# A change to a kernel

A Trainium2 kernel in raw Bass. Each change is traced through the code before it is run; then its result is given, and at the end why.

## The inputs

From the reference program:

~~~python
kernel_name = 'mk_adj_preln_d2_adj_r2_6ce142'
_drawn_inputs = setup_inputs
def setup_inputs(seed: int=0):
    np.random.seed(seed)
    _w = jnp.asarray
    def _rec_inputs():
        import jax
        import jax.numpy as jnp
        _gk = jax.random.key(seed)
        x = -0.0002928 + 1 * jax.random.normal(jax.random.fold_in(_gk, 1), (4096, 256), jnp.float32)
        _w = (1.0 + jnp.arange(4096, dtype=jnp.float32)) ** (-0.5)
        _w = _w / _w.mean()
        _pij = jnp.clip(0.000488281 * _w[:, None] * _w[None, :], 0.0, 1.0)
        _a = jax.random.uniform(jax.random.fold_in(_gk, 2), (4096, 4096)) < _pij
        _af = _a.astype(jnp.float32)
        adj = _af
        return (x, adj)
    x, adj = _rec_inputs()
    def _L0_gnn_setup():
        import jax, jax.numpy as jnp
        import numpy as np
        N = 4096
        D_IN = 256
        HEADS = 8
        DPH = 256 // HEADS
        EDGE_P = 0.01
        key = jax.random.key(seed)
        k1, k2, k3 = jax.random.split(key, 3)
        H = jax.random.normal(k1, (N, D_IN), dtype=jnp.float32)
        adj = (jax.random.uniform(k2, (N, N)) < EDGE_P).astype(jnp.float32)
        limit = float(np.sqrt(6.0 / (D_IN + DPH)))
        W = jax.random.uniform(k3, (HEADS, D_IN, DPH), jnp.float32, -limit, limit)
        b = jnp.zeros((HEADS, DPH), jnp.float32)
        return {'H': H, 'adj': adj, 'W': W, 'b': b}
    _L0_gnn_all = _L0_gnn_setup()
    _L0_gnn_in = {k: v for k, v in _L0_gnn_all.items() if k in ('W', 'b')}
    del _L0_gnn_all
    def _L1_gnn_setup():
        import jax, jax.numpy as jnp
        import numpy as np
        N = 4096
        DIN = 256
        DOUT = 256
        key = jax.random.key(seed)
        k1, k2, k3 = jax.random.split(key, 3)
        H_in = jax.random.normal(k1, (N, DIN), dtype=jnp.float32)
        u = jax.random.uniform(k2, (N, N), dtype=jnp.float32)
        upper = (u < 0.005).astype(jnp.float32)
        upper = jnp.triu(upper, k=1)
        A = upper + upper.T
        limit = np.sqrt(6.0 / (DIN + DOUT)).astype(np.float32)
        W = jax.random.uniform(k3, (DIN, DOUT), dtype=jnp.float32, minval=-limit, maxval=limit)
        return {'H_in': H_in, 'A': A, 'W': W}
    _L1_gnn_all = _L1_gnn_setup()
    _L1_gnn_in = {k: v for k, v in _L1_gnn_all.items() if k in ('W',)}
    del _L1_gnn_all
    return {'x': x, 'adj': adj, 'L0_gnn_W': _L0_gnn_in['W'], 'L0_gnn_b': _L0_gnn_in['b'], 'L1_gnn_W': _L1_gnn_in['W']}
def setup_inputs(seed=0):
    import zlib
    import numpy as np
    out = dict(_drawn_inputs(seed))
    spreads = {'L0_gnn_b': (0.0, 0.1)}
    factors = {}
    for name, (base, spread) in spreads.items():
        noise = np.random.default_rng([zlib.crc32(name.encode()), seed]).standard_normal(out[name].shape)
        drawn = base * np.exp(spread * noise) if base else spread * noise
        out[name] = jnp.asarray(drawn.astype(out[name].dtype))
    for name, factor in factors.items():
        out[name] = (out[name] * factor).astype(out[name].dtype)
    return out
~~~

## The kernel

This version passes the check below. Parts that the changes do not touch are left out, as marked.

~~~python
from contextlib import ExitStack
import numpy as np
import concourse.bass as bass
from concourse import mybir
from concourse.alu_op_type import AluOpType as ALU
DT = mybir.dt
ACT = mybir.ActivationFunctionType
P = 128
N = 4096
D = 256
BLOCKS = N // P
# ... lines 12 to 22 stand in the diff
CHECKS0 = KEPT * GROUPS
# ... lines 24 to 39 stand in the diff
    return ALL0 + (c != 0) * GROUPS + g
class Chain:
    def __init__(self, engine, sem):
        self.engine, self.sem, self.base, self.count = engine, sem, 0, 0
# ... lines 44 to 51 left out
def build(nc, x_in, adj_in, w0_in, w1_in, b_in, out):
    with ExitStack() as ctx:
        def sb(name, shape, dt):
            return ctx.enter_context(nc.sbuf_tensor(name, shape, dt))
        def sem(name):
            return ctx.enter_context(nc.semaphore(name))
        kept = sb("kept", [P, KEPT * GROUPS * GROUP], DT.float8e5)
        ring = sb("ring", [P, RING * GROUP], DT.float8e5)
# ... lines 60 to 67 stand in the diff
        bad = sb("bad", [P, ALL0], DT.float32)
        byte_sum = sb("byte_sum", [P, 2, GROUP // 2], DT.uint16)
        edge_sum = sb("edge_sum", [P, 2, CHUNK], DT.bfloat16)
        per_edge = sb("per_edge", [P, 1], DT.bfloat16)
        eye = sb("eye", [P, P], DT.float32)
        eye8 = sb("eye8", [P, P], DT.float8e5)
        bn = sb("bn", [P, BATCH, 6], DT.float32)
        mean_twice = sb("mean_twice", [P, 2, BATCH], DT.float32)
        mean_diff = sb("mean_diff", [P, BATCH], DT.float32)
        m2_sum = sb("m2_sum", [P, BATCH], DT.float32)
        radicand = sb("radicand", [P, 2, CHUNKS, 2 * BATCH], DT.float32)
        root = sb("root", [P, 2, CHUNKS, 2 * BATCH], DT.float32)
        inv = sb("inv", [P, 2, CHUNKS, 2 * BATCH], DT.float32)
        newton = sb("newton", [P, 2 * BATCH], DT.float32)
        norm_scale = sb("norm_scale", [P, 2, BLOCKS], DT.float32)
        norm_bias = sb("norm_bias", [P, 2, BLOCKS], DT.float32)
# ... lines 84 to 95 stand in the diff
        ring32 = ring[:].bitcast(DT.uint32)
        eye32 = eye8[:].bitcast(DT.uint32)
        kept_f32 = kept[:].bitcast(DT.float32)
        taken = 0
        def take(*shape):
            nonlocal taken
            size = int(np.prod(shape))
            part = kept_f32[:, taken:taken + size]
# ... lines 104 to 109 stand in the diff
        gen_radicands, gen_root, gen_inv, gen_newton = (take(2 * BLOCKS) for _ in range(4))
        gen_mean_twice, gen_mean_diff, gen_m2_sum, gen_scale, gen_bias = (take(BLOCKS) for _ in range(5))
        x_loaded = [sem(f"x_loaded{b}") for b in range(CHUNKS)]
        staged = [sem(f"staged{s}") for s in range(STAGES)]
        w_loaded = sem("w_loaded")
        bias_loaded = sem("bias_loaded")
        cast_done = sem("cast_done")
        check_done = sem("check_done")
# ... lines 118 to 124 stand in the diff
        radicand_ready = sem("radicand_ready")
        root_ready = sem("root_ready")
# ... lines 127 to 136 left out
        out_ready = sem("out_ready")
# ... lines 138 to 142 left out
        flag_ready = sem("flag_ready")
        gen_x_loaded = sem("gen_x_loaded")
        gen_w_loaded = sem("gen_w_loaded")
# ... lines 146 to 152 left out
        gen_evacuated = sem("gen_evacuated")
# ... lines 154 to 158 left out
        def tile8(c, g):
# ... lines 160 to 162 left out
            s = g % RING
            return ring[:, s * GROUP:(s + 1) * GROUP]
        def any_bad(engine):
            engine.wait_ge(flag_ready, 1)
            return engine.value_load(flag[0:1, 0:1], min_val=0, max_val=N * N) > 0
        @block.sync
        def _(sp):
            def load(c, g, n, casts, checks=None):
                s = n % STAGES
                if casts is not None:
                    sp.wait_ge(cast_done, casts)
                if checks is not None:
                    sp.nop(nofuse=True)
                    sp.wait_ge(check_done, checks)
                src = adj_in[c, :, g * GROUP:(g + 1) * GROUP] if isinstance(c, int) else \
                    adj_in[bass.ds(c, 1), :, g * GROUP:(g + 1) * GROUP].rearrange("a p f -> (a p) f")
                sp.dma_start(stage[:, s, :], src).then_inc(staged[s], 16)
            def load_x(b):
                sp.dma_start(xs[:, b * BATCH:(b + 1) * BATCH, :],
# ... lines 182 to 188 stand in the diff
            load_x(0)
            load_x(1)
            for n in range(2 * GROUPS):
# ... lines 192 to 194 left out
                if n == 3:
                    sp.dma_start(bias[:], b_in.partition_broadcast(P)).then_inc(bias_loaded, 16)
                if n == 15:
                    load_w(w0_in)
# ... lines 199 to 201 left out
            with sp.Fori(3, KEPT_LAST + 1) as c:
# ... lines 203 to 207 left out
            for c in (0, CHUNKS - 1):
                for g in range(GROUPS):
                    n = load_index(1, c, g)
                    load(c, g, n, n - STAGES + 1, max(CHECKS0, CHECKS0 + n - ALL0 - STAGES + 1))
                    if c == 0 and g == 6:
                        sp.wait_ge(w_product, CHUNKS * BATCH)
                        load_w(w1_in)
            for half in range(2):
                first = (CHUNKS - 1) * BATCH + half * BATCH // 2
                sp.wait_ge(out_ready, CHUNKS + half)
                sp.dma_start(out[:, first * D:(first + BATCH // 2) * D],
                             xs[:, first:first + BATCH // 2, :].rearrange("p j d -> p (j d)")).then_inc(last_stored, 16)
            sp.wait_ge(last_stored, 32)
# ... lines 221 to 231 stand in the diff
                                sp.wait_ge(gen_rows, c + (layer * CHUNKS + GEN_FIRST))
                            else:
                                sp.wait_ge(gen_used, c * GROUPS + (layer * ALL0 + g - 1))
                                if layer == 0:
                                    sp.nop(nofuse=True)
                                    sp.wait_ge(gen_added, c * GEN_ADDS + (2 * g - 1))
                            sp.nop(nofuse=True)
                            sp.dma_start(stage[:, g % 2, :], adj_in[bass.ds(c, 1), :, g * GROUP:(g + 1) * GROUP]
                                         .rearrange("a p f -> (a p) f")).then_inc(gen_tile[g % 2], 16)
        @block.tensor
        def _(pe):
            def w_products(layer, c, j):
                def degrees():
                    pe.wait_ge(edge_sums, c + 1)
                    for i in range(BATCH):
# ... lines 247 to 253 stand in the diff
                    pe.wait_ge(degrees_read, c)
                if j == 2 and isinstance(layer, int):
                    if layer == 0:
                        degrees()
# ... lines 258 to 268 stand in the diff
                    pe.wait_ge(half_split_ready, 1)
                    with pe.If(layer == 1):
# ... lines 271 to 280 left out
                for i in range(GROUP_BLOCKS):
                    m = g * GROUP_BLOCKS + i
# ... lines 283 to 289 stand in the diff
            pe.wait_ge(consts, 4)
            with pe.Fori(0, 2) as layer:
# ... lines 292 to 311 stand in the diff
            with pe.If(any_bad(pe)):
                with pe.Fori(0, 2) as layer:
                    pe.wait_ge(gen_h_ready, layer + 1)
                    pe.nop(nofuse=True)
                    with pe.Fori(0, CHUNKS) as c:
                        pe.wait_ge(gen_evacuated, layer * (2 * CHUNKS) + c * 2 + GEN_FIRST)
                        for g in range(GROUPS):
                            pe.wait_ge(gen_tile[g % 2], layer * (ALL0 * 8) + c * (GROUPS * 8) + (g // 2 + 1) * 16)
# ... lines 320 to 326 stand in the diff
                            if g == 0:
# ... lines 328 to 334 stand in the diff
                        pe.wait_ge(gen_w_loaded, layer * 16 + 16)
                        pe.wait_ge(gen_rows, layer * CHUNKS + c + GEN_FIRST)
                        with pe.If(layer == 0):
                            pe.wait_ge(gen_added, c * GEN_ADDS + GEN_ADDS)
                            for j in range(BATCH):
                                nc.tensor.matmul(ps_gen_degrees[:, j:j + 1], gen_sums[:, j * P:(j + 1) * P], ones[:],
# ... lines 341 to 347 stand in the diff
        def _(act):
            act.wait_ge(consts, 2)
            act.activation(eye8[:], eye[:], ACT.Copy, scale=A_UNIT, saturate=False).then_inc(diag_added, 1)
            def cast(layer, c, g):
# ... lines 352 to 361 stand in the diff
                                     saturate=False).then_inc(cast_done, 1)
            def square_roots(layer, b):
                k = 4 if layer == 0 else 8
                act.wait_ge(radicand_ready, layer * CHUNKS + b + 1)
                nc.scalar.activation(root[:, layer, b, 0:k], radicand[:, layer, b, 0:k], ACT.Sqrt
                                     ).then_inc(root_ready, 1)
            def normalise(layer, b):
# ... lines 369 to 371 left out
                if layer == 0 and b == 0:
                    for half in range(2):
                        pair = slice(2 * half, 2 * half + 2)
                        for j in (2 * half, 2 * half + 1):
                            last = nc.scalar.activation(hfull[:, 0, j, :], xs[:, j, :], ACT.Relu,
                                                        bias=norm_bias[:, 0, j:j + 1], scale=norm_scale[:, 0, j:j + 1])
                        h_sem, high_sem = ((half_h_ready, half_high_ready), (h_ready, high_ready))[half]
                        last.then_inc(h_sem, 1)
                        act.wait_ge(h_sem, 1)
                        nc.scalar.activation(hsplit[:, pair, 0, :], hfull[:, 0, pair], ACT.Copy).then_inc(high_sem, 1)
                    return
                for j in range(BATCH):
                    m = b * BATCH + j
                    last = nc.scalar.activation(hfull[:, b % 2, j, :], xs[:, m, :], ACT.Relu,
                                                bias=norm_bias[:, layer, m:m + 1], scale=norm_scale[:, layer, m:m + 1])
                last.then_inc(h_ready, 1)
                if layer == 1:
                    act.wait_ge(pe_groups, (CHUNKS - 1) * GROUPS + 2 * b + 2)
# ... lines 390 to 403 stand in the diff
            square_roots(0, 1)
            for b in range(CHUNKS):
                for g in (2 * b, 2 * b + 1):
                    if g > 0:
                        cast(0, 0, g)
                    cast(0, 1, g)
                if b + 2 < CHUNKS:
# ... lines 411 to 437 stand in the diff
                    normalise(1, (g - 10) // 2)
            cast(1, 0, 0)
# ... lines 440 to 449 stand in the diff
            cast(1, 0, 6)
            square_roots(1, CHUNKS - 1)
# ... lines 452 to 464 stand in the diff
                act.nop(nofuse=True).then_inc(gen_evacuated, GEN_FIRST)
                for layer in range(2):
# ... lines 467 to 469 left out
                    with act.Fori(0, CHUNKS) as c:
# ... lines 471 to 474 left out
                        else:
                            with act.If(c > 0):
# ... lines 477 to 483 stand in the diff
            def statistics(layer, b):
                turn = b % 2 if layer == 0 else 0
# ... lines 486 to 489 left out
                for j in range(BATCH):
                    chain.step(nc.vector.bn_stats(bn[:, j, :], block_of(xs, b * BATCH + j)))
                mean_even, m2_even, mean_odd, m2_odd = (bn[:, :, i] for i in (1, 2, 4, 5))
                chain.settle()
                chain.step(nc.vector.tensor_tensor(mean_twice[:, turn], mean_even, mean_odd, ALU.add))
                chain.step(nc.vector.tensor_tensor(mean_diff[:], mean_even, mean_odd, ALU.subtract))
                chain.step(nc.vector.tensor_tensor(m2_sum[:], m2_even, m2_odd, ALU.add))
                chain.settle()
                chain.step(nc.vector.scalar_tensor_tensor(out=mean_diff[:], in0=mean_diff[:], scalar=0.25,
                                                          in1=mean_diff[:], op0=ALU.mult, op1=ALU.mult))
                chain.step(nc.vector.tensor_scalar(m2_sum[:], m2_sum[:], 1.0 / D, EPS, ALU.mult, ALU.add))
                chain.settle()
                nc.vector.tensor_tensor(part_of(radicand, layer, b, 0, BATCH), m2_sum[:], mean_diff[:], ALU.add
                                        ).then_inc(radicand_ready, 1)
            def block_of(t, m):
                return t[:, m, :] if isinstance(m, int) else t[:, bass.ds(m, 1), :].rearrange("p a d -> p (a d)")
            def part_of(t, layer, b, lo, hi):
                v = t[:, layer]
                return v[:, b, lo:hi] if isinstance(b, int) else \
                    v[:, bass.ds(b, 1), lo:hi].rearrange("p a d -> p (a d)")
# ... lines 510 to 512 left out
            def scales(layer, b, between=()):
# ... lines 514 to 534 left out
                nc.vector.scalar_tensor_tensor(
                    out=four_of(norm_bias, layer, b), in0=mean_twice[:, b % 2 if layer == 0 else 0], scalar=-0.5,
                    in1=four_of(norm_scale, layer, b), op0=ALU.mult, op1=ALU.mult).then_inc(norm_ready, 1)
                for work in between:
                    work()
            def split(layer, b):
                if layer == 0 and b == 0:
                    for half, (high_sem, low_sem) in enumerate(((half_high_ready, half_split_ready),
                                                                (high_ready, split_ready))):
                        pair = slice(2 * half, 2 * half + 2)
                        dve.wait_ge(high_sem, 1)
                        nc.vector.tensor_tensor(hsplit[:, pair, 1, :], hfull[:, 0, pair], hsplit[:, pair, 0, :],
                                                ALU.subtract).then_inc(low_sem, 1)
# ... lines 548 to 550 left out
                nc.vector.tensor_tensor(low, hfull[:, b % 2], high, ALU.subtract).then_inc(split_ready, 1)
            def check(index, n, staged_count):
                s = n % STAGES
                dve.wait_ge(staged[s], staged_count)
                if not (isinstance(index, int) and index == 0):
                    dve.wait_ge(check_done, index)
# ... lines 557 to 560 left out
            def add_degrees(c, g, turn):
                dve.wait_ge(cast_done, position(c, g) + 1)
                words = GROUP // 2
                if not isinstance(c, int):
# ... lines 565 to 567 left out
                else:
                    tile = ring16[:, g % RING * words:(g % RING + 1) * words]
                total = byte_sum[:, turn]
                if g == 0:
                    if not (isinstance(c, int) and c < 2):
                        dve.wait_ge(edge_sums, c - 1)
                    nc.vector.tensor_copy(total, tile).then_inc(deg_added, 1)
                else:
                    dve.wait_ge(deg_added, position(c, g) - (isinstance(c, int) and c < 2))
                    nc.vector.tensor_tensor(total, total, tile, ALU.add).then_inc(deg_added, 1)
            def fold_degrees(c, turn):
                half = GROUP // 4
                low, high = byte_sum[:, turn, 0:half], byte_sum[:, turn, half:]
# ... lines 581 to 586 stand in the diff
                    dve.wait_ge(biased, c + 1)
                if j == 2:
                    nc.vector.tensor_scalar(part_of(radicand, 1, c, BATCH, 2 * BATCH), ps_deg, 1.0, None, ALU.add
                                            ).then_inc(degrees_read, 1)
                rows = block_of(xs, c * BATCH + j)
                nc.vector.tensor_tensor(rows, ps_w[j % 2][:, 0:D], rows, ALU.add).then_inc(w_read, 1)
                if j == BATCH - 1:
                    dve.wait_ge(radicand_ready, c + CHUNKS)
                    dve.wait_ge(norm_ready, c + CHUNKS)
# ... lines 596 to 623 stand in the diff
            dve.wait_ge(x_loaded[1], 16)
            statistics(0, 1)
            split(0, 0)
            scales(0, 1)
            for b in range(CHUNKS):
# ... lines 629 to 637 left out
                    statistics(0, b + 2)
                    scales(0, b + 2, work)
# ... lines 640 to 645 stand in the diff
                for g in range(GROUPS):
# ... lines 647 to 663 stand in the diff
            with dve.Fori(3, KEPT_LAST, 2) as c:
                chain.base, chain.count = (c - 3) * STEPS0 + before, 0
# ... lines 666 to 668 left out
            chain.base, chain.count = 0, before + (KEPT_LAST - 2) * STEPS0
            for g in range(GROUPS):
# ... lines 671 to 678 stand in the diff
                    split(1, (12, 14, 15).index(g))
            fold_degrees(CHUNKS - 1, 1)
            def check1(c, g):
                n = load_index(1, c, g)
                check(CHECKS0 + n - ALL0, n, 16 * (n // STAGES + 1))
            split(1, 3)
# ... lines 685 to 694 stand in the diff
            epilogue0(CHUNKS - 1, 3)
            split(1, 6)
            check1(0, 5)
            scales(1, CHUNKS - 1)
            check1(0, 6)
# ... lines 700 to 720 stand in the diff
                dve.wait_ge(last_stored, 32)
                dve.nop(nofuse=True).then_inc(gen_rows, GEN_FIRST)
# ... lines 723 to 725 left out
                for layer in range(2):
# ... lines 727 to 730 left out
                    with dve.Fori(0, BLOCKS) as m:
                        nc.vector.bn_stats(gen_bn[:, bass.ds(m, 1), :].rearrange("p a d -> p (a d)"), block_of(xs, m)
# ... lines 733 to 736 left out
                    steps.step(nc.vector.tensor_tensor(gen_mean_twice, mean_even, mean_odd, ALU.add))
                    steps.step(nc.vector.tensor_tensor(gen_mean_diff, mean_even, mean_odd, ALU.subtract))
                    steps.link(nc.vector.tensor_tensor(gen_m2_sum, m2_even, m2_odd, ALU.add))
                    steps.step(nc.vector.scalar_tensor_tensor(out=gen_mean_diff, in0=gen_mean_diff, scalar=0.25,
                                                              in1=gen_mean_diff, op0=ALU.mult, op1=ALU.mult))
# ... lines 742 to 752 left out
                    if layer == 0:
                        scale = gen_inv[:, 0:BLOCKS]
                    else:
                        scale = gen_scale
# ... lines 757 to 759 left out
                    with dve.Fori(0, BLOCKS) as m:
                        nc.vector.tensor_scalar(block_of(gen_h, m), block_of(xs, m), scale[:, bass.ds(m, 1)],
                                                gen_bias[:, bass.ds(m, 1)], ALU.mult, ALU.add).then_inc(gen_step, 1)
                    steps.count += BLOCKS
                    steps.settle()
                    nc.vector.tensor_scalar(gen_h[:], gen_h[:], 0.0, None, ALU.max).then_inc(gen_h_ready, 1)
                    dve.wait_ge(gen_h_ready, layer + 1)
                    with dve.Fori(0, CHUNKS) as c:
# ... lines 768 to 774 left out
                        nc.vector.tensor_scalar(gen_own, gen_h[:, bass.ds(c * BATCH, BATCH), :], float(layer), None,
                                                ALU.mult).then_inc(gen_own_ready, 1)
                        if layer == 0:
                            nc.vector.memset(gen_sums, 0.0).then_inc(gen_added, 1)
                            for g in range(GROUPS):
                                dve.wait_ge(gen_tile[g % 2], c * (GROUPS * 8) + (g // 2 + 1) * 16)
                                for i in range(GROUP_BLOCKS):
                                    dve.wait_ge(gen_added, c * GEN_ADDS + (2 * g + i + 1))
                                    nc.vector.tensor_tensor(gen_sums, gen_sums, stage[:, g % 2, i * CHUNK:(i + 1) * CHUNK],
                                                            ALU.add).then_inc(gen_added, 1)
                        dve.wait_ge(gen_product, c + (layer * CHUNKS + 1))
                        rows = [block_of(xs, c * BATCH + j) for j in range(BATCH)]
                        if layer == 0:
                            nc.vector.tensor_scalar(gen_radicands[:, bass.ds(c * BATCH + BLOCKS, BATCH)], ps_gen_degrees,
                                                    1.0, None, ALU.add).then_inc(gen_step, 1)
                            for j in range(BATCH):
                                nc.vector.tensor_tensor(rows[j], rows[j], bias[:], ALU.add).then_inc(gen_step, 1)
                            dve.wait_ge(gen_step, c * (BATCH + 1) + (steps.count + BATCH + 1))
                            for j in range(BATCH):
                                last = nc.vector.tensor_tensor(rows[j], rows[j], gen_product_bank[j], ALU.add)
                        else:
                            dve.wait_ge(gen_rows, c + (CHUNKS + GEN_FIRST))
                            for j in range(BATCH):
                                nc.vector.tensor_scalar(hfull[:, 0, j, :], gen_product_bank[j],
                                                        gen_inv[:, bass.ds(c * BATCH + (BLOCKS + j), 1)], 0.0,
                                                        ALU.mult, ALU.max).then_inc(gen_step, 1)
                            dve.wait_ge(gen_step, c * BATCH + (steps.count + BATCH))
                            for j in range(BATCH):
                                last = nc.vector.tensor_tensor(rows[j], hfull[:, 0, j, :], rows[j], ALU.add)
                        last.then_inc(gen_rows, 1)
                    steps.count += CHUNKS * (BATCH + 1 - layer)
        @block.gpsimd
        def _(pool):
# ... lines 808 to 812 left out
            pool.memset(ones[:], 1.0).then_inc(consts, 1)
            for b in range(1, CHUNKS):
                high, low = (hsplit[:, b * BATCH:(b + 1) * BATCH, i, :] for i in range(2))
                pool.wait_ge(h_ready, b + 1)
                pool.tensor_copy(high, hfull[:, b % 2]).then_inc(high_ready, 1)
                pool.wait_ge(high_ready, b + 1)
                pool.wait_ge(split_ready, b)
                pool.tensor_tensor(low, hfull[:, b % 2], high, ALU.subtract).then_inc(split_ready, 1)
            pool.wait_ge(bias_loaded, 16)
            for b in range(CHUNKS):
                rows = xs[:, b * BATCH:(b + 1) * BATCH, :]
# ... lines 824 to 828 left out
            def add_eye(words, base):
                for j in range(diagonals):
                    o = base + j * step
                    d = words[:, o:o + P // 4] if isinstance(o, int) else words[:, bass.ds(o, P // 4)]
                    last = nc.gpsimd.tensor_tensor(d, d, eye32, ALU.add)
                last.then_inc(diag_added, 1)
# ... lines 835 to 840 left out
            for b in range(CHUNKS - 1):
                pool.wait_ge(out_ready, b + 1)
                pool.dma_start(out[:, b * BATCH * D:(b + 1) * BATCH * D],
                               xs[:, b * BATCH:(b + 1) * BATCH, :].rearrange("p j d -> p (j d)")).then_inc(stored, 16)
# ... lines 845 to 847 left out
            with pool.If(any_bad(pool)):
                pool.wait_ge(gen_rows, 2 * CHUNKS + GEN_FIRST)
                pool.dma_start(out.rearrange("p (m d) -> p m d", d=D), xs[:]).then_inc(gen_stored, 16)
# ... lines 851 to 869 left out
~~~

## The check

Each version is built for the chip and then run in the instruction-level simulator with its race detector on. The run must end, and the outputs must be finite and agree with the reference within bounds. A version can fail by a data race, a semaphore race, a deadlock, NaN or inf, wrong values, a read of memory that it has not written, or a refusal by the build. The simulator fills memory that was never written with NaN and refuses most reads of bytes that still belong to an earlier tile. The race detector takes semaphore waits and drains, with what follows from them, as order. Queue order serves between TensorE's matmuls and transposes, except in the row-tile case below; on another engine it does not order a compute instruction's write after an earlier compute instruction's read, whatever the distance. It also counts as data races, when nothing orders them, two engines on one PSUM bank and 32-partition quadrant, reads included; two matmuls from different row tiles of one tiling mode into one bank and quadrant; and two Pool instructions in which different Q7 cores both read or both write the same 16 partitions, the cores being counted from each operand's start partition. A wait on an engine's compute instruction covers its earlier compute instructions. Most reads of SBUF or PSUM bytes last written under another tensor's name are refused, padding included.

## Change 1, to the kernel above

~~~diff
--- before.py
+++ after.py
@@ -12,11 +12,12 @@
 CHUNK = 512
 CHUNKS = N // CHUNK
 BATCH = CHUNK // P
+HALF = CHUNK // 2
 GROUP_BLOCKS = 2
 GROUP = GROUP_BLOCKS * CHUNK
 GROUPS = BLOCKS // GROUP_BLOCKS
 STAGES = 4
-RING = 8
+RING = 6
 KEPT_FIRST, KEPT_LAST = 1, CHUNKS - 2
 KEPT = KEPT_LAST - KEPT_FIRST + 1
 ALL0 = CHUNKS * GROUPS
@@ -24,16 +25,24 @@
 H_SCALE = 2.0 ** 11
 A_UNIT = 2.0 ** -14
 S_UNSCALE = 1.0 / (H_SCALE * A_UNIT)
-BANKS_OF = (0, 1, 2, 0, 1, 0, 1, 2)
+BANKS_OF = (0, 1, 2, 0, 2, 0, 1, 2)
 EPS = 1e-5
+HALVES, PE_BLOCKS, READS = (4, 8), (2, 3, 6, 7), (6, 7, 10, 11)
+HALVES_EARLY, PE_EARLY, READS_EARLY = ((0, 4), (8, 12)), ((1, 2, 4, 5), (9, 10, 12, 13)), ((2, 3, 6, 7), (10, 11, 14, 15))
+PE_TURN = (0, 1, 3, 4)
 BYTE_UNIT = 4.0
 GEN_FIRST = 1
 GEN_ADDS = 2 * GROUPS + 1
 STEPS0 = (BATCH + 5) + 6 + 1
 def position(c, g):
     return 2 * g + c if isinstance(c, int) and c < 2 else c * GROUPS + g
-def ring_use(layer, c, g):
-    return (2 * layer + (c != 0)) * GROUPS + g
+def ring_last(layer, c, g):
+    if g >= RING:
+        return layer, c, g - RING
+    if (layer, c) == (0, 0):
+        return None
+    before = (layer, 0) if c else (layer - 1, CHUNKS - 1)
+    return *before, max(h for h in range(GROUPS) if h % RING == g)
 def load_index(layer, c, g):
     if layer == 0:
         return position(c, g)
@@ -60,8 +69,8 @@
         stage = sb("stage", [P, STAGES, GROUP], DT.float32)
         hsplit = sb("hsplit", [P, BLOCKS, 2, D], DT.float16)
         xs = sb("xs", [P, BLOCKS, D], DT.float32)
-        w = sb("w", [P, 2, D], DT.float32)
-        st = sb("st", [P, 2, CHUNK], DT.float32)
+        w = sb("w", [P, 2, 2, D], DT.float32r)
+        st = sb("st", [P, 2, 2, HALF], DT.float32r)
         bias = sb("bias", [P, D], DT.float32)
         hfull = sb("hfull", [P, 2, BATCH, D], DT.float32)
         bad_out = sb("bad_out", [P, GROUP], DT.uint8)
@@ -84,12 +93,14 @@
         bad_row = sb("bad_row", [P, 1], DT.float32)
         ones = sb("ones", [P, 1], DT.float32)
         flag = sb("flag", [1, 1], DT.int32)
-        ps_s = [[ctx.enter_context(nc.psum_tensor(f"ps_s{a}{q}", [P, CHUNK], DT.float32)) for q in range(2)]
-                for a in range(3)]
+        ps_s = [ctx.enter_context(nc.psum_tensor(f"ps_s{a}", [P, 2, CHUNK], DT.float32)) for a in range(3)]
         ps_w = [ctx.enter_context(nc.psum_tensor(f"ps_w{j}", [P, CHUNK], DT.float32)) for j in range(2)]
         ps_deg = ps_w[0][:, D:D + BATCH]
-        gen_product_bank = [bank[:, 0:D] for bank in (ps_s[1][0], ps_s[1][1], ps_w[0], ps_w[1])]
-        ps_gen_degrees = ps_s[2][1][:, 0:BATCH]
+        gen_product_bank = [bank[:, 0:D] for bank in (ps_s[1][:, 0], ps_s[1][:, 1], ps_w[0], ps_w[1])]
+        ps_gen_degrees = ps_s[2][:, 1, 0:BATCH]
+        st32 = st[:].bitcast(DT.float32)
+        w32 = w[:].bitcast(DT.float32)
+        w_whole = edge_sum[:].rearrange("p a n -> p (a n)").bitcast(DT.float32).rearrange("p (q e) -> p q e", q=2)
         kept16 = kept[:].bitcast(DT.uint16)
         kept32 = kept[:].bitcast(DT.uint32)
         ring16 = ring[:].bitcast(DT.uint16)
@@ -104,6 +115,8 @@
             taken += size
             return part.rearrange("p (a b) -> p a b", b=shape[1]) if len(shape) == 2 else part
         gen_h = take(BLOCKS, D)
+        gen_st = take(2, CHUNK)
+        gen_w = take(2, D)
         gen_sums = take(CHUNK)
         gen_own = take(BATCH, D)
         gen_bn = take(BLOCKS, 6)
@@ -118,7 +131,10 @@
         deg_added = sem("deg_added")
         edge_sums = sem("edge_sums")
         pe_groups = sem("pe_groups")
-        s_evacuated = sem("s_evacuated")
+        w_high_ready = sem("w_high_ready")
+        w_ready = sem("w_ready")
+        st_high_ready = sem("st_high_ready")
+        st_ready = sem("st_ready")
         w_product = sem("w_product")
         w_read = sem("w_read")
         degrees_read = sem("degrees_read")
@@ -182,7 +198,7 @@
                              x_in[:, b * BATCH * D:(b + 1) * BATCH * D].rearrange("p (j d) -> p j d", d=D)
                              ).then_inc(x_loaded[b], 16)
             def load_w(w_in):
-                sp.dma_start(w[:], w_in.rearrange("(q p) e -> p q e", p=P)).then_inc(w_loaded, 16)
+                sp.dma_start(w_whole, w_in.rearrange("(q p) e -> p q e", p=P)).then_inc(w_loaded, 16)
             def free_of(n):
                 before = n - STAGES
                 return (None, None) if before < 0 else (before + 1, before // 2 + 1 if before % 2 else None)
@@ -221,11 +237,11 @@
             with sp.If(any_bad(sp)):
                 sp.wait_ge(stored, 16 * (CHUNKS - 1))
                 sp.dma_start(xs[:], x_in.rearrange("p (m d) -> p m d", d=D)).then_inc(gen_x_loaded, 16)
-                sp.dma_start(w[:], w0_in.rearrange("(q p) e -> p q e", p=P)).then_inc(gen_w_loaded, 16)
+                sp.dma_start(gen_w, w0_in.rearrange("(q p) e -> p q e", p=P)).then_inc(gen_w_loaded, 16)
                 for layer in range(2):
                     if layer == 1:
                         sp.wait_ge(gen_product, CHUNKS)
-                        sp.dma_start(w[:], w1_in.rearrange("(q p) e -> p q e", p=P)).then_inc(gen_w_loaded, 16)
+                        sp.dma_start(gen_w, w1_in.rearrange("(q p) e -> p q e", p=P)).then_inc(gen_w_loaded, 16)
                     with sp.Fori(0, CHUNKS) as c:
                         for g in range(GROUPS):
                             if g < 2:
@@ -247,7 +263,7 @@
                         nc.tensor.matmul(ps_deg[:, i:i + 1], edge_sum[:, c % 2, i * P:(i + 1) * P], per_edge[:],
                                          start=True, stop=True)
                 if j == 0:
-                    pe.wait_ge(w_loaded, layer * 16 + 16)
+                    pe.wait_ge(w_ready, layer + 1)
                 if j >= 2 or c > 0:
                     pe.wait_ge(w_read, layer * (CHUNKS * BATCH) + (c * BATCH + j - 1))
                 if j == 0 and c > 0:
@@ -258,11 +274,13 @@
                 elif j == 2:
                     with pe.If(layer == 0):
                         degrees()
+                if j % 2 == 0:
+                    pe.wait_ge(st_ready, layer * (2 * CHUNKS) + (2 * c + j // 2 + 1))
+                n = j % 2 * P
                 for q in range(2):
-                    if j == 0:
-                        pe.wait_ge(s_evacuated, layer * (2 * CHUNKS) + (2 * c + q + 1))
-                    last = nc.tensor.matmul(ps_w[j % 2][:, 0:D], st[:, q, j * P:(j + 1) * P], w[:, q, :],
-                                            start=q == 0, stop=q == 1)
+                    for a, b in ((0, 0), (0, 1), (1, 0)):
+                        last = nc.tensor.matmul(ps_w[j % 2][:, 0:D], st[:, a, q, n:n + P], w[:, b, q, :],
+                                                start=q == 0 and a == b, stop=q == 1 and a == 1)
                 last.then_inc(w_product, 1)
             def products(layer, c, g):
                 if c == 0 and g == 0:
@@ -283,7 +301,7 @@
                     for q in range(2):
                         for part in range(2):
                             last = nc.tensor.matmul(
-                                ps_s[BANKS_OF[c]][q][:], hsplit[:, m, part, q * P:(q + 1) * P],
+                                ps_s[BANKS_OF[c]][:, q, :], hsplit[:, m, part, q * P:(q + 1) * P],
                                 tile8(c, g)[:, i * CHUNK:(i + 1) * CHUNK],
                                 start=m == 0 and part == 0, stop=m == BLOCKS - 1 and part == 1)
                 last.then_inc(pe_groups, 1)
@@ -292,20 +310,20 @@
                 for g in range(GROUPS):
                     products(layer, 0, g)
                     products(layer, 1, g)
-                    if g < BATCH:
+                    if g in PE_TURN:
                         with pe.If(layer == 1):
-                            w_products(0, CHUNKS - 1, g)
+                            w_products(0, CHUNKS - 1, PE_TURN.index(g))
                 for c in range(2, CHUNKS):
                     for g in range(GROUPS):
                         products(layer, c, g)
-                        if c == 2 and 1 <= g <= BATCH:
-                            w_products(layer, 0, g - 1)
-                        if c == 2 and 7 <= g < 7 + BATCH:
-                            w_products(layer, 1, g - 7)
-                        if c > 2 and g % 2 == 1 and g // 2 < BATCH:
-                            w_products(layer, c - 1, g // 2)
+                        if c == 2 and g in PE_EARLY[0]:
+                            w_products(layer, 0, PE_EARLY[0].index(g))
+                        if c == 2 and g in PE_EARLY[1]:
+                            w_products(layer, 1, PE_EARLY[1].index(g))
+                        if c > 2 and g in PE_BLOCKS:
+                            w_products(layer, c - 1, PE_BLOCKS.index(g))
             pe.wait_ge(bad_counted, 1)
-            nc.tensor.matmul(ps_s[BANKS_OF[0]][0][0:1, 0:1], bad_row[:], ones[:], start=True, stop=True
+            nc.tensor.matmul(ps_s[BANKS_OF[0]][0:1, 0, 0:1], bad_row[:], ones[:], start=True, stop=True
                              ).then_inc(flag_summed, 1)
             for j in range(BATCH):
                 w_products(1, CHUNKS - 1, j)
@@ -320,7 +338,7 @@
                             for i in range(GROUP_BLOCKS):
                                 m = g * GROUP_BLOCKS + i
                                 for q in range(2):
-                                    last = nc.tensor.matmul(ps_s[0][q][:], gen_h[:, m, q * P:(q + 1) * P],
+                                    last = nc.tensor.matmul(ps_s[0][:, q, :], gen_h[:, m, q * P:(q + 1) * P],
                                                             stage[:, g % 2, i * CHUNK:(i + 1) * CHUNK],
                                                             start=m == 0, stop=m == BLOCKS - 1)
                             last.then_inc(gen_used, 1)
@@ -328,7 +346,7 @@
                                 pe.wait_ge(gen_own_ready, layer * CHUNKS + c + 1)
                                 for j in range(BATCH):
                                     for q in range(2):
-                                        nc.tensor.matmul(ps_s[0][q][:, j * P:(j + 1) * P],
+                                        nc.tensor.matmul(ps_s[0][:, q, j * P:(j + 1) * P],
                                                          gen_own[:, j, q * P:(q + 1) * P], eye[:],
                                                          start=False, stop=False)
                         pe.wait_ge(gen_evacuated, layer * (2 * CHUNKS) + c * 2 + (GEN_FIRST + 2))
@@ -341,7 +359,7 @@
                                                  start=True, stop=True)
                         for j in range(BATCH):
                             for q in range(2):
-                                last = nc.tensor.matmul(gen_product_bank[j], st[:, q, j * P:(j + 1) * P], w[:, q, :],
+                                last = nc.tensor.matmul(gen_product_bank[j], gen_st[:, q, j * P:(j + 1) * P], gen_w[:, q, :],
                                                         start=q == 0, stop=q == 1)
                         last.then_inc(gen_product, 1)
         @block.scalar
@@ -352,10 +370,9 @@
                 n = load_index(layer, c, g)
                 act.wait_ge(staged[n % STAGES], 16 * (n // STAGES + 1))
                 if not KEPT_FIRST <= c <= KEPT_LAST:
-                    u = ring_use(layer, c, g) - RING
-                    if u >= 0:
-                        ulayer, rest = divmod(u, 2 * GROUPS)
-                        uc, ug = (CHUNKS - 1) * (rest // GROUPS), rest % GROUPS
+                    last = ring_last(layer, c, g)
+                    if last is not None:
+                        ulayer, uc, ug = last
                         act.wait_ge(pe_groups, ulayer * ALL0 + position(uc, ug) + 1)
                         act.wait_ge(deg_added, min(ALL0, ulayer * ALL0 + position(uc, ug) + 1))
                 nc.scalar.activation(tile8(c, g), stage[:, n % STAGES, :], ACT.Copy, scale=A_UNIT,
@@ -390,14 +407,16 @@
                     act.wait_ge(h_ready, CHUNKS + b + 1)
                     nc.scalar.activation(hsplit[:, b * BATCH:(b + 1) * BATCH, 0, :], hfull[:, b % 2], ACT.Copy
                                          ).then_inc(high_ready, 1)
-            def evacuate(layer, c):
+            def split_w(layer):
+                act.wait_ge(w_loaded, layer * 16 + 16)
+                nc.scalar.activation(w[:, 0], w_whole, ACT.Copy).then_inc(w_high_ready, 1)
+            def evacuate(layer, c, half):
                 k = layer * CHUNKS + c
                 act.wait_ge(pe_groups, layer * ALL0 + position(c, GROUPS - 1) + 1)
-                if k > 0:
-                    act.wait_ge(w_product, BATCH * k)
-                for q in range(2):
-                    nc.scalar.activation(st[:, q, :], ps_s[BANKS_OF[c]][q][:], ACT.Copy, scale=S_UNSCALE
-                                         ).then_inc(s_evacuated, 1)
+                if k > 0 or half > 0:
+                    act.wait_ge(w_product, BATCH * k + 2 * half)
+                nc.scalar.activation(st[:, 0], ps_s[BANKS_OF[c]][:, :, half * HALF:(half + 1) * HALF], ACT.Copy,
+                                     scale=S_UNSCALE).then_inc(st_high_ready, 1)
             square_roots(0, 0)
             cast(0, 0, 0)
             normalise(0, 0)
@@ -411,27 +430,28 @@
                     square_roots(0, b + 2)
                 if b + 1 < CHUNKS:
                     normalise(0, b + 1)
+                if b == CHUNKS - 2:
+                    split_w(0)
             for g in range(GROUPS):
                 cast(0, 2, g)
-                if g == 0:
-                    evacuate(0, 0)
-                if g == 6:
-                    evacuate(0, 1)
-                if g == 8:
+                for before in range(2):
+                    if g in HALVES_EARLY[before]:
+                        evacuate(0, before, HALVES_EARLY[before].index(g))
+                if g == 10:
                     square_roots(1, 0)
-                if g == 14:
-                    square_roots(1, 1)
             for c in range(3, CHUNKS - 1):
                 for g in range(GROUPS):
                     cast(0, c, g)
-                    if g == 4:
-                        evacuate(0, c - 1)
+                    if c == 3 and g == 1:
+                        square_roots(1, 1)
+                    if g in HALVES:
+                        evacuate(0, c - 1, HALVES.index(g))
                     if g == 14:
                         square_roots(1, c - 1)
             for g in range(GROUPS):
                 cast(0, CHUNKS - 1, g)
-                if g == 4:
-                    evacuate(0, CHUNKS - 2)
+                if g in HALVES:
+                    evacuate(0, CHUNKS - 2, HALVES.index(g))
                 if g == 13:
                     square_roots(1, CHUNKS - 2)
                 if g in (10, 12, 14):
@@ -440,10 +460,11 @@
             normalise(1, 3)
             cast(1, 0, 1)
             normalise(1, 4)
-            evacuate(0, CHUNKS - 1)
+            evacuate(0, CHUNKS - 1, 0)
             cast(1, 0, 2)
             normalise(1, 5)
             cast(1, 0, 3)
+            evacuate(0, CHUNKS - 1, 1)
             cast(1, 0, 4)
             normalise(1, 6)
             cast(1, 0, 5)
@@ -452,13 +473,19 @@
             normalise(1, 7)
             for g in range(7, GROUPS):
                 cast(1, 0, g)
+            split_w(1)
             for g in range(RING):
                 cast(1, CHUNKS - 1, g)
-            for c in range(CHUNKS - 1):
-                evacuate(1, c)
-            for g in range(RING, GROUPS):
+            for c in range(CHUNKS - 2):
+                evacuate(1, c, 0)
+                evacuate(1, c, 1)
+            cast(1, CHUNKS - 1, RING)
+            evacuate(1, CHUNKS - 2, 0)
+            evacuate(1, CHUNKS - 2, 1)
+            for g in range(RING + 1, GROUPS):
                 cast(1, CHUNKS - 1, g)
-            evacuate(1, CHUNKS - 1)
+            evacuate(1, CHUNKS - 1, 0)
+            evacuate(1, CHUNKS - 1, 1)
             with act.If(any_bad(act)):
                 act.wait_ge(stored, 16 * (CHUNKS - 1))
                 act.wait_ge(last_stored, 32)
@@ -477,7 +504,7 @@
                                 act.wait_ge(gen_product, c)
                                 act.nop(nofuse=True)
                         for q in range(2):
-                            nc.scalar.activation(st[:, q, :], ps_s[0][q][:], ACT.Copy).then_inc(gen_evacuated, 1)
+                            nc.scalar.activation(gen_st[:, q, :], ps_s[0][:, q, :], ACT.Copy).then_inc(gen_evacuated, 1)
         @block.vector
         def _(dve):
             chain = Chain(dve, dve_step)
@@ -581,6 +608,14 @@
                 dve.wait_ge(deg_added, position(c, GROUPS - 1) + 1)
                 chain.link(nc.vector.tensor_tensor(low, low, high, ALU.add))
                 nc.vector.tensor_copy(edge_sum[:, turn], low.bitcast(DT.uint8)).then_inc(edge_sums, 1)
+            def split_w(layer):
+                dve.wait_ge(w_high_ready, layer + 1)
+                nc.vector.tensor_tensor(w[:, 1], w_whole, w32[:, 0], ALU.subtract).then_inc(w_ready, 1)
+            def split_st(layer, c, pair, half):
+                dve.wait_ge(st_high_ready, c * 2 + (layer * (2 * CHUNKS) + half + 1))
+                nc.vector.scalar_tensor_tensor(out=st[:, 1], in0=ps_s[pair][:, :, half * HALF:(half + 1) * HALF],
+                                               scalar=S_UNSCALE, in1=st32[:, 0], op0=ALU.mult, op1=ALU.subtract
+                                               ).then_inc(st_ready, 1)
             def epilogue0(c, j):
                 dve.wait_ge(w_product, c * BATCH + (j + 1))
                 if j == 0:
@@ -596,28 +631,32 @@
                     dve.wait_ge(w_read, c * BATCH + BATCH)
                     dve.nop(nofuse=True)
                     statistics(1, c)
-            def epilogue1(c):
+            def epilogue1(c, pair):
                 if not (isinstance(c, int) and c == 0):
                     dve.wait_ge(out_ready, c)
-                if isinstance(c, int) and c == CHUNKS - 1:
-                    for j in range(BATCH):
-                        dve.wait_ge(w_product, 2 * CHUNKS * BATCH - BATCH + j + 1)
-                        nc.vector.tensor_scalar(hfull[:, 0, j, :], ps_w[j % 2][:, 0:D],
-                                                part_of(inv, 1, c, BATCH + j, BATCH + j + 1), 0.0, ALU.mult, ALU.max
-                                                ).then_inc(w_read, 1)
-                        dve.wait_ge(w_read, 2 * CHUNKS * BATCH - BATCH + j + 1)
-                        rows = block_of(xs, c * BATCH + j)
-                        last = nc.vector.tensor_tensor(rows, hfull[:, 0, j, :], rows, ALU.add)
-                        if j % 2 == 1:
-                            last.then_inc(out_ready, 1)
-                    return
                 for j in range(BATCH):
+                    if j % 2 == 0:
+                        split_st(1, c, pair, j // 2)
                     dve.wait_ge(w_product, c * BATCH + (CHUNKS * BATCH + j + 1))
                     nc.vector.tensor_scalar(hfull[:, 0, j, :], ps_w[j % 2][:, 0:D], part_of(inv, 1, c, BATCH + j, BATCH + j + 1),
                                             0.0, ALU.mult, ALU.max).then_inc(w_read, 1)
                 dve.wait_ge(w_read, c * BATCH + (CHUNKS * BATCH + BATCH))
                 rows = xs[:, c * BATCH:(c + 1) * BATCH, :] if isinstance(c, int) else xs[:, bass.ds(c * BATCH, BATCH), :]
                 nc.vector.tensor_tensor(rows, hfull[:, 0], rows, ALU.add).then_inc(out_ready, 1)
+            def last_epilogue1():
+                c, done = CHUNKS - 1, (2 * CHUNKS - 1) * BATCH
+                dve.wait_ge(out_ready, c)
+                for half in range(2):
+                    split_st(1, c, BANKS_OF[c], half)
+                    for j in (2 * half, 2 * half + 1):
+                        dve.wait_ge(w_product, done + j + 1)
+                        nc.vector.tensor_scalar(hfull[:, 0, j, :], ps_w[j % 2][:, 0:D],
+                                                part_of(inv, 1, c, BATCH + j, BATCH + j + 1), 0.0, ALU.mult, ALU.max
+                                                ).then_inc(w_read, 1)
+                        dve.wait_ge(w_read, done + j + 1)
+                        rows = block_of(xs, c * BATCH + j)
+                        last = nc.vector.tensor_tensor(rows, hfull[:, 0, j, :], rows, ALU.add)
+                    last.then_inc(out_ready, 1)
             dve.wait_ge(x_loaded[0], 16)
             statistics(0, 0)
             scales(0, 0)
@@ -640,6 +679,8 @@
                 else:
                     for piece in work:
                         piece()
+            split_w(0)
+            dve.wait_ge(w_ready, 1)
             fold_degrees(0, 0)
             fold_degrees(1, 1)
             def checked_chunk(c, turn, staged_base):
@@ -647,17 +688,20 @@
                     check((c - 1) * GROUPS + g, g, staged_base + 16 * (g // STAGES + 1))
                     add_degrees(c, g, turn)
                     if isinstance(c, int) and c == 2:
-                        if 2 <= g < 2 + BATCH:
-                            epilogue0(0, g - 2)
-                        if g == 7:
+                        for before in range(2):
+                            if g in HALVES_EARLY[before]:
+                                split_st(0, before, BANKS_OF[before], HALVES_EARLY[before].index(g))
+                            if g in READS_EARLY[before]:
+                                epilogue0(before, READS_EARLY[before].index(g))
+                        if g == 12:
                             scales(1, 0)
-                        if 9 <= g < 9 + BATCH:
-                            epilogue0(1, g - 9)
                     else:
                         if g == 3:
                             scales(1, c - 2)
-                        if g % 2 == 1 and 5 <= g < 5 + 2 * BATCH:
-                            epilogue0(c - 1, (g - 5) // 2)
+                        if g in HALVES:
+                            split_st(0, c - 1, BANKS_OF[2 if turn else 3], HALVES.index(g))
+                        if g in READS:
+                            epilogue0(c - 1, READS.index(g))
                 fold_degrees(c, turn)
             checked_chunk(2, 0, 2 * 16 * GROUPS // STAGES)
             before = chain.count
@@ -671,8 +715,10 @@
                 add_degrees(CHUNKS - 1, g, 1)
                 if g == 1:
                     scales(1, CHUNKS - 3)
-                if g % 2 == 1 and 5 <= g < 5 + 2 * BATCH:
-                    epilogue0(CHUNKS - 2, (g - 5) // 2)
+                if g in HALVES:
+                    split_st(0, CHUNKS - 2, BANKS_OF[CHUNKS - 2], HALVES.index(g))
+                if g in READS:
+                    epilogue0(CHUNKS - 2, READS.index(g))
                 if g == 13:
                     scales(1, CHUNKS - 2)
                 if g in (12, 14, 15):
@@ -685,10 +731,12 @@
             check1(0, 0)
             split(1, 4)
             check1(0, 1)
+            split_st(0, CHUNKS - 1, BANKS_OF[CHUNKS - 1], 0)
+            check1(0, 2)
             epilogue0(CHUNKS - 1, 0)
-            check1(0, 2)
             epilogue0(CHUNKS - 1, 1)
             split(1, 5)
+            split_st(0, CHUNKS - 1, BANKS_OF[CHUNKS - 1], 1)
             epilogue0(CHUNKS - 1, 2)
             check1(0, 3)
             check1(0, 4)
@@ -700,21 +748,24 @@
             split(1, 7)
             for g in range(7, GROUPS):
                 check1(0, g)
+            split_w(1)
             for g in range(8):
                 check1(CHUNKS - 1, g)
-            epilogue1(0)
-            with dve.Fori(1, CHUNKS - 2) as c:
-                epilogue1(c)
+            for c in (0, 1):
+                epilogue1(c, BANKS_OF[c])
+            with dve.Fori(2, CHUNKS - 3, 2) as c:
+                epilogue1(c, BANKS_OF[2])
+                epilogue1(c + 1, BANKS_OF[3])
             for g in range(8, 12):
                 check1(CHUNKS - 1, g)
-            epilogue1(CHUNKS - 2)
+            epilogue1(CHUNKS - 2, BANKS_OF[CHUNKS - 2])
             for g in range(12, GROUPS):
                 check1(CHUNKS - 1, g)
             dve.wait_ge(check_done, ALL0)
             nc.vector.tensor_reduce(bad_row[:], bad[:], mybir.AxisListType.X, ALU.add).then_inc(bad_counted, 1)
             dve.wait_ge(flag_summed, 1)
-            nc.vector.tensor_copy(flag[:], ps_s[BANKS_OF[0]][0][0:1, 0:1]).then_inc(flag_ready, 1)
-            epilogue1(CHUNKS - 1)
+            nc.vector.tensor_copy(flag[:], ps_s[BANKS_OF[0]][0:1, 0, 0:1]).then_inc(flag_ready, 1)
+            last_epilogue1()
             with dve.If(any_bad(dve)):
                 steps = Chain(dve, gen_step)
                 dve.wait_ge(stored, 16 * (CHUNKS - 1))
~~~

### Trace

1. Hunks in order.
 - Constants: `RING` 8→6, `BANKS_OF[4]` 1→2, new half-chunk turn tables, and `ring_last` for `ring_use`.
 - Tensors: `w` and `st` become float32r with a high/low axis. `ps_s[a]` becomes one two-bank tensor. `w_whole` views `edge_sum`. `gen_st` and `gen_w` come from `kept`.
 - Semaphores: `s_evacuated` goes; `w_high_ready`, `w_ready`, `st_high_ready` and `st_ready` come.
 - SP: the W loads go to `w_whole` or `gen_w`.
 - PE: three products per `q`, new turns, `st_ready` waits per half.
 - ACT: `split_w`, `evacuate` by half, a new order at both layer ends.
 - DVE: `split_w`, `split_st`, `epilogue1(c, pair)`, `last_epilogue1`, a new order.

2. W staging. `edge_sum` is 2·512·2 = 2048 B per partition, and `w_whole` is 2·256·4 = 2048 B, so it fits exactly and under the same tensor. W0 is read by ACT and then DVE before `dve.wait_ge(w_ready, 1)`, which stands ahead of `fold_degrees(0, 0)`. W1 is loaded only after `sp.wait_ge(w_product, CHUNKS * BATCH)`, i.e. 32, when every layer-0 `degrees()` matmul has read `edge_sum`. The same count frees `w` for rewriting.

3. PSUM banks. Do ACT and DVE read one pair at once? Half 0 on DVE follows `st_high_ready`. ACT's half 1 waits for `w_product` ≥ 4k+2, which needs PE turns 0 and 1, which need `st_ready` from DVE's half 0. The next chunk's half 0 waits for 4(k+1). All are ordered, and `st` reuse is ordered by the same chain. Bank reuse: chunk 4 takes pair 2 after chunk 2, whose products stand in chunk 3 on PE; chunk 5 takes pair 0 after chunk 3; chunk 7 takes pair 2 after chunk 4; layer 1's chunk 2 follows `w_products(0, 7, ·)`. TensorE issues in order and has by then waited for `st_ready`.

4. Pairs in DVE loops. `checked_chunk` with turn 1 runs c = 3, 5 and reads chunks 2, 4, both in pair 2; turn 0 at c = 4, 6 reads chunks 3, 5, both in pair 0. The layer-1 loop `Fori(2, 5, 2)` gives 2,3 then 4,5 with pairs 2 and 0. These agree with the new table.

5. Accumulation. `start=q == 0 and a == b` is true only for (0,0) at q = 0, and the stop falls on (1,0) at q = 1: one group of six matmuls in 256 columns. `degrees()` at j = 2 precedes the group in `ps_w[0]`, and the product's start clears bits but not data, as the Trainium skill's PSUM page states. `ps_deg` therefore survives.

6. Ring of six. `ring_last(0,7,0)` gives (0,0,12), `(1,0,4)` gives (0,7,10), and `(1,7,6)` gives (1,7,0): each the true last occupant. Pool's base for the diagonal tile is left out.

7. Early chunk 2. ACT evacuates chunk 0 at g = 0, 4; DVE splits at 0, 4; PE multiplies at 1, 2, 4, 5; DVE reads at 2, 3, 6, 7. The half-1 wait `w_product` ≥ 2 needs PE at g = 2, whose tile is cast before ACT's g = 4. Chunk 1 repeats this at 8, 12. `scales(1, 0)` at 12 has its root from ACT's g = 10. `mean_twice` is read there, before `statistics(1, 1)` at 15 writes it.

8. Layer boundary. DVE's `split_st(0, 7, 0)` needs ACT's `evacuate(0, CHUNKS - 1, 0)`, after `normalise(1, 4)`; PE turns at g = 0, 1 need casts (1,0,0) and (1,0,1), which are earlier. `evacuate(0, 7, 1)` waits for 30, supplied by those turns. Turns 2 and 3 at g = 3, 4 need casts 3 and 4; cast 4's load needs only one layer-1 check. This drains.

9. Layer-1 tail, with STAGES = 4. ACT's order is casts (1,7,0..5), evacuations of chunks 0 to 5, `cast(1, CHUNKS - 1, RING)` (g = 6), `evacuate(1, CHUNKS - 2, 0)`, `evacuate(1, CHUNKS - 2, 1)`, then casts 7 to 15. DVE's order is checks 0..7, epilogues 0..5, `for g in range(8, 12): check1(CHUNKS - 1, g)`, then `epilogue1(CHUNKS - 2, ...)`. Does DVE's check of g = 11 need a cast that ACT has not reached?

10. Numbers. The load index of (1,7,11) is 128+16+11 = 155, slot 3. `check1` passes `16 * (n // STAGES + 1)` = 16·39, so `staged[3]` must hold 39 loads: indices 3, 7, ..., 155. SP issues load 155 through `load(c, g, n, n - STAGES + 1, ...)`, waiting for `cast_done` ≥ 152. Cast index 151, tile (1,7,7), makes the 152nd increment. After `cast(1, 7, 6)`, ACT has made 151. Check 10 (index 154) needs only 151 and passes; check 11 does not.

11. Can ACT reach cast 7? `evacuate(1, 6, 0)` passes. `evacuate(1, 6, 1)` has k = 14 and waits for `w_product` ≥ 4·14+2 = 58. That takes `w_products(1, 6, 0)` and `(1, 6, 1)` on PE, at chunk 7's g = 2, 3. Turn 0 waits for `st_ready` ≥ 16+12+1 = 29. Only `split_st(1, 6, pair, 0)`, inside `epilogue1(6)`, raises it from 28 to 29, and that stands after check 11 in DVE's program.

12. The cycle: DVE at check 11 waits for SP's load 155; SP waits for ACT's cast 151; ACT waits for PE's count 58; PE waits for DVE's 29th `st_ready`. Does another increment break it? The printed producers are `cast` for `cast_done`, `w_products` for `w_product`, and `split_st` for `st_ready`. Earlier, eight casts preceded the evacuations, so cast 7 was done by then; `RING` = 6 with one extra cast supplies seven. Unprinted lines in `check` stand around waits and cannot remove the printed `staged` wait.

13. Remaining place: `last_epilogue1` splits and reads in halves with matching counts, but is never reached.

14. Weighing: banks, W staging and ring reuse close. The four-way wait in layer 1's tail depends on program order and counts, not on timing, so it is met on every schedule. The forecast is a hang after all loads up to index 154.

Verdict before the run: it deadlocks (chance of passing: 4 in 100).

### Result

The version deadlocked.

~~~text
DeadlockException: Deadlock detected!
simulate(): machine quiescent with 18 timeline(s) still parked — deadlock:
  Core 0: DVE waits for SP, SP waits for ACT, ACT waits for PE, PE waits for DVE.
  The program has branches, so an instruction said to be still to come may never run.
  Core 0: DVE is stuck at I-5808 (EventSemaphore, just before kernel.py:585): staged3 (Sem111) is 608 and must be >= 624. SP I-588 (DMACopy, kernel.py:195) would add 16, but comes 1 instruction after I-586, where SP is stuck; 1 more instruction would add to it.
  Core 0: SP is stuck at I-586 (EventSemaphore, just before kernel.py:195): cast_done (Sem114) is 151 and must be >= 152. ACT I-3774 (Activation, kernel.py:378) would add 1, but com
~~~

## Trying a fix

Steps 9 to 12 found this: `staged3` 608 of 624 is check 11's load 155, `cast_done` 151 of 152 is cast 7. The message is cut inside SP's line. Check 11 has to follow `epilogue1(CHUNKS - 2, ...)`; moving it leaves ACT's order alone.

~~~diff
--- before.py
+++ after.py
@@ -757,8 +757,8 @@
                 epilogue1(c, BANKS_OF[2])
                 epilogue1(c + 1, BANKS_OF[3])
-            for g in range(8, 12):
+            for g in range(8, 11):
                 check1(CHUNKS - 1, g)
             epilogue1(CHUNKS - 2, BANKS_OF[CHUNKS - 2])
-            for g in range(12, GROUPS):
+            for g in range(11, GROUPS):
                 check1(CHUNKS - 1, g)
             dve.wait_ge(check_done, ALL0)
~~~

Check 10 needs load 154 and 151 casts, which ACT has made. DVE then raises `st_ready` to 29, PE reaches 58, ACT evacuates half 1 and makes cast 7, whose load 151 needs no later check. PE's turn at g = 7 follows that cast, so the epilogue ends and check 11 finds its load. Check order and totals stay. The risk is a race or wrong value that the hang hid, chiefly in the new split or `last_epilogue1`. Chance of passing: 82 in 100.

The patched version passed the check.

The run confirms that the printed order now ends and agrees with the reference, though the patched version was not run on a chip. The patch cures the fault and gives up only check 11's place ahead of `epilogue1(CHUNKS - 2, ...)`. The try's "has to follow" is too strong: on ACT, cast 7 could instead precede `evacuate(1, CHUNKS - 2, 1)`, since its ring wait needs only group (1,7,1), before PE's turns. That place was not tried.

## Why change 1 failed

The deciding rule is from the code: each engine meets its waits in program order, so a check may stand ahead of an epilogue only if its load needs no cast that waits for that epilogue. Before the change, `for g in range(RING)` with `RING = 8` put eight casts ahead of the evacuations. A chip would hang too: the Trainium skill's page on hangs names unsatisfiable semaphore waits as a cause.

The trace in hindsight. Steps 9 to 12 decided it, and they hold when recounted. Step 4 lies beside unprinted loop lines, step 6 left Pool's diagonal base open, and step 12 reasoned past the unprinted lines of `check`; the message confirms the cycle of engines and the counts at which DVE and SP stand. ACT's 58 and PE's 29 come from the code, since the message is cut before them. The patched version's pass closes the doubts on ring reuse, bank pairs and `last_epilogue1` for the simulator only.

To carry over. When a change moves casts behind evacuations that need another engine's work, or moves checks ahead of that work, recount how many casts precede each evacuation against the load index that the checks ahead of that work require.
